# A change to a kernel

A Trainium2 kernel in Tile for eight cores. Each change is traced through the code before it is run; then its result is given, and at the end why.

## The inputs

From the reference program:

~~~python
kernel_name = 'mk_adj_resnorm_d4_adj_256_89f9fb'
~~~

The reference program's inputs, by name, type and shape, before any split over the cores:

~~~text
x: bfloat16 [16, 1024, 256]
adj: bfloat16 [16, 1024, 1024]
L0_gnn_W_q: bfloat16 [256, 256]
L0_gnn_W_k: bfloat16 [256, 256]
L0_gnn_W_v: bfloat16 [256, 256]
L0_gnn_W_e: bfloat16 [8, 1]
L0_gnn_W_o: bfloat16 [256, 256]
L1_gnn_gamma: bfloat16 [256]
L1_gnn_beta: bfloat16 [256]
L1_gnn_W_self: bfloat16 [256, 256]
L1_gnn_W_neigh: bfloat16 [256, 256]
L2_gnn_W_rel: bfloat16 [256, 256]
L2_gnn_b_rel: bfloat16 [256]
L2_gnn_W_root: bfloat16 [256, 256]
L2_gnn_ln_gamma: bfloat16 [256]
L2_gnn_ln_beta: bfloat16 [256]
L3_gnn_eps: bfloat16 [1]
L3_gnn_W1: bfloat16 [256, 512]
L3_gnn_b1: bfloat16 [512]
L3_gnn_W2: bfloat16 [512, 256]
L3_gnn_b2: bfloat16 [256]
~~~

## The kernel

This version passes the check below.

~~~python
from collections import deque
from contextlib import ExitStack
import concourse.bass as bass
from concourse import mybir
from concourse.masks import make_identity
from concourse.replica_groups import get_cc_xor_peer_info
BF = mybir.dt.bfloat16
F32 = mybir.dt.float32
I32 = mybir.dt.int32
ACT = mybir.ActivationFunctionType
ALU = mybir.AluOpType
PSUM = bass.MemoryType.PSUM
BIG = 1e30
EPS = 1e-5
NB, T, D, H, HD = 2, 8, 256, 8, 32
IB = 256
DVE_HEADS = ((), ())
def input_shard_spec():
    ax = ("core_a", "core_b", "hbm")
    return {"x": (ax, None, None), "adj": (ax, None, None)}
def kernel(tc, ins, outs):
    with ExitStack() as es:
        _body(tc, tc.nc, ins, outs, es)
def _body(tc, nc, ins, outs, es):
    nc.scalar.preload_act_table_set("natural_log_exp_and_others")
    const = es.enter_context(tc.tile_pool(name="const", bufs=1))
    sb = es.enter_context(tc.tile_pool(name="sb", bufs=2))
    small = es.enter_context(tc.tile_pool(name="small", bufs=4))
    ps_ = es.enter_context(tc.tile_pool(name="ps", bufs=1, space=PSUM))
    def bank(shape, dt, tag="mm"):
        return ps_.tile(shape, dt, name=tag, tag=tag, bufs={"sc": 5, "mm": 3}[tag])
    xnat = [const.tile([128, T, D], BF, name=f"x0_{b}") for b in range(NB)]
    nat = {}
    def load_x(b):
        nc.sync.dma_start(out=xnat[b][:], in_=ins["x"][b].rearrange("(p t) f -> p t f", t=T))
    def load_adj(b, c):
        nat[b, c] = sb.tile([128, 2, 1024], BF, name="nat", tag="nat", bufs=3)
        nc.sync.dma_start(out=nat[b, c][:], in_=ins["adj"][b].rearrange("(p t) j -> p t j", t=T)[:, 2 * c : 2 * c + 2, :])
    def load_w(name, kt, cols, eng, temp=False):
        w = sb.tile([128, kt, cols], BF, name="P", tag="P", bufs=8) if temp else const.tile([128, kt, cols], BF, name="w_" + name)
        eng.dma_start(out=w[:], in_=ins[name].rearrange("(k p) o -> p k o", p=128))
        return w
    load_x(0)
    we_b = const.tile([128, H], BF, name="we_b")
    nc.scalar.dma_start(out=we_b[:], in_=ins["L0_gnn_W_e"].rearrange("h o -> (o h)").partition_broadcast(128))
    wk, wq = (load_w("L0_gnn_W_" + c, 2, D, nc.scalar, True) for c in "kq")
    load_adj(0, 0)
    wv = load_w("L0_gnn_W_v", 2, D, nc.scalar, True)
    load_adj(0, 1)
    wo = load_w("L0_gnn_W_o", 2, D, nc.sync, True)
    load_adj(0, 2)
    warm = sb.tile([128, 512], BF, name="P", tag="P", bufs=8)
    nc.gpsimd.memset(warm[:], 0.0)
    ident = const.tile([128, 128], BF, name="ident")
    make_identity(nc, ident[:])
    pow2 = const.tile([128, H], F32, name="pow2")
    for h in range(H):
        nc.gpsimd.memset(pow2[:, h : h + 1], float(1 << h))
    eps_t = const.tile([128, 1], F32, name="eps_t")
    nc.gpsimd.memset(eps_t[:], EPS)
    vx = [const.tile([128, T, H, HD + 1], BF, name=f"vx{b}") for b in range(NB)]
    for b in range(NB):
        nc.gpsimd.memset(vx[b][:, :, :, HD : HD + 1], 1.0)
    wef = const.tile([128, H], F32, name="wef")
    neg = const.tile([128, H], F32, name="neg")
    sgn = const.tile([128, H], F32, name="sgn")
    mask = const.tile([128, 1], F32, name="mask")
    maski = const.tile([128, 1], I32, name="maski")
    diag = const.tile([128, H, 128], BF, name="diag")
    def edge_weights():
        nc.vector.tensor_copy(out=wef[:], in_=we_b[:])
        nc.vector.tensor_scalar(out=neg[:], in0=wef[:], scalar1=0.0, scalar2=None, op0=ALU.is_lt)
        nc.vector.tensor_scalar(out=sgn[:], in0=neg[:], scalar1=-2.0, scalar2=1.0, op0=ALU.mult, op1=ALU.add)
        nc.vector.tensor_tensor(out=neg[:], in0=neg[:], in1=pow2[:], op=ALU.mult)
        nc.vector.reduce_sum(out=mask[:], in_=neg[:], axis=mybir.AxisListType.X)
        nc.vector.tensor_copy(out=maski[:], in_=mask[:])
        nc.vector.tensor_tensor(out=wef[:], in0=wef[:], in1=sgn[:], op=ALU.mult)
        nc.vector.tensor_scalar(out=wef[:], in0=wef[:], scalar1=1e-20, scalar2=None, op0=ALU.max)
        nc.vector.tensor_tensor(out=wef[:], in0=wef[:], in1=sgn[:], op=ALU.mult)
        for h in range(H):
            nc.vector.tensor_scalar(out=diag[:, h, :], in0=ident[:], scalar1=wef[:, h : h + 1], scalar2=None, op0=ALU.mult)
    def signs(eng, heads):
        v = eng.value_load(maski[0:1, 0:1], min_val=0, max_val=255)
        return {h: eng.snap((v >> h) & 1, min_val=0, max_val=1) for h in heads}
    wT = {}
    def w_transpose(nm, w, eng, tag="sc"):
        ps = bank([128, 2, D], BF, tag)
        for kt in range(2):
            for ot in range(2):
                nc.tensor.transpose(ps[:, kt, ot * 128 : (ot + 1) * 128], w[:, ot, kt * 128 : (kt + 1) * 128], ident[:])
        wT[nm] = const.tile([128, 2, D], BF, name=f"wT{nm}")
        eng(out=wT[nm][:], in_=ps[:])
    adjT = [const.tile([128, T, 1024], BF, name=f"adjT{b}") for b in range(NB)]
    qT = [const.tile([128, 2, 1024], BF, name=f"qT{b}") for b in range(NB)]
    kT = [const.tile([128, 2, 1024], BF, name=f"kT{b}") for b in range(NB)]
    s_in = [const.tile([128, T], F32, name=f"s_in{b}") for b in range(NB)]
    s_out = [const.tile([128, T], F32, name=f"s_out{b}") for b in range(NB)]
    apn = {}
    for b in range(NB):
        nc.gpsimd.memset(s_out[b][:], 0.0)
    xT = [None] * NB
    def cp(e, out, in_):
        (nc.scalar.copy if e == "A" else nc.vector.tensor_copy)(out=out, in_=in_)
    def x_transpose(b, tag, e):
        xT[b] = sb.tile([128, 2, 1024], BF, name="xT", tag="xT", bufs=1)
        for f in range(2):
            ps = bank([128, 1024], BF, tag)
            for t in range(T):
                nc.tensor.transpose(ps[:, t * 128 : (t + 1) * 128], xnat[b][:, t, f * 128 : (f + 1) * 128], ident[:])
            cp(e[f], xT[b][:, f, :], ps[:])
    def proj(b, nm, hg, ih, tag, e):
        dst = (qT if nm == "q" else kT)[b]
        ps = bank([128, 512], F32, tag)
        sl = slice(ih * 512, (ih + 1) * 512)
        for k in range(2):
            nc.tensor.matmul(ps[:], wT[nm][:, k, hg * 128 : (hg + 1) * 128], xT[b][:, k, sl], start=(k == 0), stop=(k == 1))
        if nm == "k":
            cp(e, dst[:, hg, sl], ps[:])
        elif e == "A":
            nc.scalar.mul(out=dst[:, hg, sl], in_=ps[:], mul=HD**-0.5)
        else:
            nc.vector.tensor_scalar(out=dst[:, hg, sl], in0=ps[:], scalar1=HD**-0.5, scalar2=None, op0=ALU.mult)
    def vproj(b, j2, tag, e):
        ps = bank([128, 2, D], F32, tag)
        for u in range(2):
            for k in range(2):
                jt = j2 * 2 + u
                nc.tensor.matmul(ps[:, u, :], xT[b][:, k, jt * 128 : (jt + 1) * 128], wT["v"][:, k, :], start=(k == 0), stop=(k == 1))
        cp(e, vx[b][:, j2 * 2 : j2 * 2 + 2, :, 0:HD], ps[:].rearrange("p u (h d) -> p u h d", d=HD))
    def adj_T(b, c, u, tag, e):
        ps = bank([128, T, 128], BF, tag)
        for tj in range(T):
            nc.tensor.transpose(ps[:, tj, :], nat[b, c][:, u, bass.DynSlice(tj, 128, T)], ident[:])
        t = 2 * c + u
        cp(e, adjT[b][:, :, t * 128 : (t + 1) * 128], ps[:])
    def adj_mask(b, c, u, pool_an):
        if u == 0:
            apn[b, c] = sb.tile([128, 2, T, IB], BF, name="apn", tag="apn", bufs=2)
        src = adjT[b][:, :, (2 * c + u) * 128 : (2 * c + u + 1) * 128]
        us = slice(u * 128, (u + 1) * 128)
        m = sb.tile([128, T, 128], BF, name="msk", tag="msk", bufs=2)
        nc.vector.tensor_scalar(out=m[:], in0=src, scalar1=0.0, scalar2=-BIG, op0=ALU.is_equal, op1=ALU.mult)
        nc.vector.tensor_tensor(out=apn[b, c][:, 0, :, us], in0=src, in1=m[:], op=ALU.add)
        (nc.gpsimd if pool_an else nc.vector).tensor_tensor(out=apn[b, c][:, 1, :, us], in0=src, in1=m[:], op=ALU.subtract)
    def pool_sum(dst, src, n, length):
        t = sb.tile([128, 1024], F32, name="tree", tag="tree", bufs=1)
        v = t[:, 0 : n * length // 2].rearrange("p (n l) -> p n l", n=n)
        half = length // 2
        nc.gpsimd.tensor_tensor(out=v, in0=src[:, :, 0:half], in1=src[:, :, half:length], op=ALU.add)
        while half > 2:
            half //= 2
            nc.gpsimd.tensor_tensor(out=v[:, :, 0:half], in0=v[:, :, 0:half], in1=v[:, :, half : 2 * half], op=ALU.add)
        nc.gpsimd.tensor_tensor(out=dst, in0=v[:, :, 0], in1=v[:, :, 1], op=ALU.add)
    def degrees(b, c):
        pool_sum(s_in[b][:, 2 * c : 2 * c + 2], nat[b, c][:], 2, 1024)
        z = small.tile([128, T], F32, name="dg", tag="dg")
        pool_sum(z[:], adjT[b][:, :, c * 256 : (c + 1) * 256], T, 256)
        nc.gpsimd.tensor_tensor(out=s_out[b][:], in0=z[:], in1=s_out[b][:], op=ALU.add)
    def inv_sqrt(dst, sg, n):
        z = small.tile([128, n], F32, name="z", tag=f"z{n}")
        nc.vector.tensor_scalar(out=z[:], in0=dst, scalar1=0.0, scalar2=None, op0=ALU.is_equal)
        nc.vector.tensor_tensor(out=dst, in0=dst, in1=z[:], op=ALU.add)
        nc.vector.tensor_scalar(out=z[:], in0=z[:], scalar1=-sg, scalar2=sg, op0=ALU.mult, op1=ALU.add)
        yield
        nc.scalar.activation(out=dst, in_=dst, func=ACT.Ln)
        nc.scalar.activation(out=dst, in_=dst, func=ACT.Exp, scale=-0.5)
        yield
        nc.vector.tensor_tensor(out=dst, in0=dst, in1=z[:], op=ALU.mult)
    att = {}
    rs = [const.tile([128, 4, 2, 2, 4], F32, name=f"rs{b}") for b in range(NB)]
    def attention(b):
        pend = deque()
        def av(n):
            while len(pend) > n:
                ib, hg, jp, r, p, acc = pend.popleft()
                for u in range(2):
                    for it in range(2):
                        first = jp == 0 and u == 0 and r == 0 and it == 0
                        last = jp == 3 and u == 1 and r == 3 and it == 1
                        if first:
                            acc.append(bank([128, 2, 4, HD + 1], F32, "mm"))
                        nc.tensor.matmul(acc[0][:, it, r, :], p[:, u, it * 128 : (it + 1) * 128], vx[b][:, jp * 2 + u, hg * 4 + r, :],
                                         start=first, stop=last, skip_group_check=True)
                if jp == 3 and r == 3:
                    w = rs[b][:, ib, hg, :, :]
                    nc.vector.reciprocal(out=w, in_=acc[0][:, :, :, HD])
                    nc.vector.tensor_tensor(out=att[b, ib][:, :, hg * 128 : (hg + 1) * 128].rearrange("p t (h d) -> p t h d", d=HD),
                                            in0=acc[0][:, :, :, 0:HD], in1=w.unsqueeze(3).to_broadcast([128, 2, 4, HD]), op=ALU.mult)
        for ib in range(4):
            isl = slice(ib * IB, (ib + 1) * IB)
            att[b, ib] = sb.tile([128, 2, D], BF, name="att", tag="att", bufs=3)
            for hg in range(2):
                acc = []
                for jp in range(4):
                    j0 = jp * 2
                    lag = len(pend)
                    sc = [None] * 4
                    def bias(r, sel):
                        return apn[b, ib][:, bass.ds(sel[hg * 4 + r], 1), j0 : j0 + 2, :].rearrange("p o j i -> p (o j) i")
                    for r in range(4):
                        sc[r] = bank([128, 2, IB], F32, "sc")
                        if r not in DVE_HEADS[b]:
                            nc.tensor.matmul(sc[r][:], diag[:, hg * 4 + r, :], bias(r, sel_pe), start=True, stop=False, skip_group_check=True)
                        if r < 3:
                            lag -= 1
                            av(max(lag, 2))
                    for u in range(2):
                        for r in range(4):
                            nc.tensor.matmul(sc[r][:, u, :], kT[b][32 * r : 32 * r + 32, hg, (j0 + u) * 128 : (j0 + u + 1) * 128],
                                             qT[b][32 * r : 32 * r + 32, hg, isl], start=(u == 0 and r in DVE_HEADS[b]), stop=(u == 1),
                                             tile_position=(32 * r, 0), skip_group_check=True)
                    av(2)
                    for r in range(4):
                        h = hg * 4 + r
                        if r in DVE_HEADS[b]:
                            nc.vector.scalar_tensor_tensor(out=sc[r][:], in0=bias(r, sel_dve), scalar=wef[:, h : h + 1], in1=sc[r][:], op0=ALU.mult, op1=ALU.add)
                    for r in range(4):
                        p = sb.tile([128, 2, IB], BF, name="P", tag="P", bufs=8)
                        nc.scalar.activation(out=p[:], in_=sc[r][:], func=ACT.Exp)
                        pend.append((ib, hg, jp, r, p, acc))
                    yield
        av(0)
        yield
    def ln(y, xo, xh=None):
        n = 2 if xh is None else 4
        st = small.tile([128, 2, 6], F32, name="st", tag="st")
        mv = small.tile([128, 2, 2], F32, name="mv", tag="mv")
        ve = small.tile([128, 4], F32, name="ve", tag="ve")
        nmr = small.tile([128, 2], F32, name="nmr", tag="nmr")
        for u in range(2):
            nc.vector.bn_stats(out=st[:, u, :], in_=y[:, u, :])
            nc.vector.bn_aggr(out=mv[:, u, :], in_=st[:, u, :])
        nc.vector.tensor_scalar(out=ve[:, 0:2], in0=mv[:, :, 1], scalar1=EPS, scalar2=None, op0=ALU.add)
        if xh is not None:
            nc.vector.reciprocal(out=ve[:, 2:4], in_=ve[:, 0:2])
            nc.vector.tensor_tensor(out=ve[:, 2:4], in0=ve[:, 2:4], in1=mv[:, :, 1], op=ALU.mult)
            nc.vector.tensor_scalar(out=ve[:, 2:4], in0=ve[:, 2:4], scalar1=EPS, scalar2=None, op0=ALU.add)
        yield
        nc.scalar.activation(out=ve[:, 0:n], in_=ve[:, 0:n], func=ACT.Ln)
        nc.scalar.activation(out=ve[:, 0:n], in_=ve[:, 0:n], func=ACT.Exp, scale=-0.5)
        yield
        nc.vector.scalar_tensor_tensor(out=nmr[:], in0=mv[:, :, 0], scalar=-1.0, in1=ve[:, 0:2], op0=ALU.mult, op1=ALU.mult)
        for u in range(2):
            nc.vector.tensor_scalar(out=xo[:, u, :], in0=y[:, u, :], scalar1=ve[:, u : u + 1], scalar2=nmr[:, u : u + 1], op0=ALU.mult, op1=ALU.add)
        if xh is not None:
            for u in range(2):
                nc.vector.tensor_scalar(out=xh[:, u, :], in0=xo[:, u, :], scalar1=ve[:, 2 + u : 3 + u], scalar2=None, op0=ALU.mult)
    class Lazy(dict):
        def __init__(self, tag, shape, bufs):
            self.tag, self.shape, self.bufs = tag, shape, bufs
        def __missing__(self, b):
            self[b] = sb.tile(self.shape, BF, name=self.tag, tag=self.tag, bufs=self.bufs)
            return self[b]
    xs = Lazy("xs", [128, T, D], 2)
    hT = Lazy("hT", [128, 2, 1024], 2)
    us = [Lazy("us", [128, T, D], 3) for _ in range(2)]
    W = {}
    done = set()
    chains = []
    def start(ch):
        next(ch)
        chains.append(ch)
    def tsl(c):
        return slice(2 * c, 2 * c + 2)
    def new(tag, dt, bufs):
        return sb.tile([128, 2, D], dt, name=tag, tag=tag, bufs=bufs)
    def to_T(b, c, src, g, be, e):
        ps = bank([128, 2, 256], BF)
        for f in range(2):
            for u in range(2):
                nc.tensor.transpose(ps[:, f, u * 128 : (u + 1) * 128], src[:, u, f * 128 : (f + 1) * 128], ident[:])
        for f in range(2):
            dst = hT[b][:, f, c * 256 : (c + 1) * 256]
            if e == "A":
                nc.scalar.activation(out=dst, in_=ps[:, f, :], func=ACT.Identity, scale=g[:, f : f + 1], bias=be[:, f : f + 1])
            else:
                nc.vector.tensor_scalar(out=dst, in0=ps[:, f, :], scalar1=g[:, f : f + 1], scalar2=be[:, f : f + 1], op0=ALU.mult, op1=ALU.add)
    def weight_mm(ps, b, c, w, start=True, stop=True):
        for u in range(2):
            t = 2 * c + u
            for k in range(2):
                nc.tensor.matmul(ps[:, u, :], hT[b][:, k, t * 128 : (t + 1) * 128], w[:, k, :], start=start and k == 0, stop=stop and k == 1)
    def post(b, c):
        ps = bank([128, 2, 256], BF)
        for f in range(2):
            for u in range(2):
                nc.tensor.transpose(ps[:, f, u * 128 : (u + 1) * 128], att[b, c][:, u, f * 128 : (f + 1) * 128], ident[:])
        aT = sb.tile([128, 2, 256], BF, name="aT", tag="aT")
        nc.vector.tensor_copy(out=aT[:], in_=ps[:])
        isq = inv_sqrt(s_in[b][:, 2 * c : 2 * c + 2], 1.0, 2)
        next(isq)
        yield -0.3
        ps = bank([128, 2, D], F32)
        for u in range(2):
            for k in range(2):
                nc.tensor.matmul(ps[:, u, :], aT[:, k, u * 128 : (u + 1) * 128], wT["o"][:, k, :], start=(k == 0), stop=(k == 1))
        y, xh = new("y", F32, 3), new("xh", BF, 3)
        nc.vector.tensor_tensor(out=y[:], in0=ps[:], in1=xnat[b][:, tsl(c), :], op=ALU.add)
        next(isq)
        l = ln(y, xs[b][:, tsl(c), :], xh)
        next(l)
        yield -0.55
        yield -0.01
        next(l)
        next(isq, None)
        yield -0.05
        next(l, None)
        yield -0.05
        to_T(b, c, xh, W["g1"], W["be1"], "D")
        yield -0.3
        ps = bank([128, 2, D], F32)
        weight_mm(ps, b, c, W["wn"])
        for u in range(2):
            t = 2 * c + u
            nc.vector.tensor_scalar(out=us[0][b][:, t, :], in0=ps[:, u, :], scalar1=s_in[b][:, t : t + 1], scalar2=None, op0=ALU.mult)
        done.add(("post", b, c))
        yield -0.55
    def chain1(b, c, ps, w):
        for u in range(2):
            t = 2 * c + u
            nc.vector.scalar_tensor_tensor(out=w[:, u, :], in0=ps[:, u, :], scalar=s_out[b][:, t : t + 1], in1=w[:, u, :], op0=ALU.mult, op1=ALU.add)
        yield
        yield
        a = new("a", F32, 2)
        nc.scalar.activation(out=a[:], in_=w[:], func=ACT.Abs)
        nc.scalar.activation(out=a[:], in_=a[:], func=ACT.Exp, scale=-1.0)
        nc.scalar.activation(out=a[:], in_=a[:], func=ACT.Ln, bias=1.0)
        nc.vector.scalar_tensor_tensor(out=w[:], in0=w[:], scalar=0.0, in1=xs[b][:, tsl(c), :], op0=ALU.max, op1=ALU.add)
        yield
        y, xh = new("y", F32, 3), new("xh", BF, 3)
        nc.vector.tensor_tensor(out=y[:], in0=w[:], in1=a[:], op=ALU.add)
        l = ln(y, xs[b][:, tsl(c), :], xh)
        next(l)
        yield
        yield
        next(l)
        yield
        next(l, None)
        yield
        to_T(b, c, xh, W["g2"], W["be2"], "A")
        yield
        ps = bank([128, 2, D], F32)
        weight_mm(ps, b, c, W["wrel"])
        nc.scalar.copy(out=us[1][b][:, tsl(c), :], in_=ps[:])
        done.add(("l1", b, c))
    def chain2(b, c, ps):
        y, xx = new("y", F32, 3), new("xx", BF, 2)
        nc.vector.tensor_scalar(out=xx[:], in0=xs[b][:, tsl(c), :], scalar1=2.0, scalar2=None, op0=ALU.mult)
        nc.vector.scalar_tensor_tensor(out=y[:], in0=ps[:], scalar=0.0, in1=xx[:], op0=ALU.max, op1=ALU.add)
        l = ln(y, xs[b][:, tsl(c), :])
        next(l)
        yield
        yield
        next(l)
        yield
        next(l, None)
        done.add(("l2", b, c))
    def chain3(b, c, ps):
        y = new("y", F32, 3)
        nc.vector.tensor_tensor(out=y[:], in0=ps[:], in1=xs[b][:, tsl(c), :], op=ALU.add)
        l = ln(y, xs[b][:, tsl(c), :])
        next(l)
        yield
        yield
        next(l)
        yield
        next(l, None)
        done.add(("l3", b, c))
        gather(b, c)
    def all_done(*key):
        return all(key + (c,) in done for c in range(4))
    def layers(b):
        while not all_done("post", b):
            yield 0
        isq = inv_sqrt(s_out[b][:], -1.0, T)
        next(isq)
        yield -0.05
        next(isq)
        yield -0.05
        next(isq, None)
        for c in range(4):
            w = new("w", F32, 4)
            ps = bank([128, 2, D], F32)
            weight_mm(ps, b, c, W["wsum"])
            nc.scalar.copy(out=w[:], in_=ps[:])
            yield 0.55
            ps = bank([128, 2, D], F32)
            for u in range(2):
                t = 2 * c + u
                for jt in range(T):
                    nc.tensor.matmul(ps[:, u, :], adjT[b][:, jt, t * 128 : (t + 1) * 128], us[0][b][:, jt, :], start=(jt == 0), stop=(jt == T - 1))
                if u == 1:
                    start(chain1(b, c, ps, w))
                yield 1.05
        while not all_done("l1", b):
            yield 0
        for c in range(4):
            ps = bank([128, 2, D], F32)
            for u in range(2):
                t = 2 * c + u
                nc.tensor.matmul(ps[:, u, :], one_row[:], W["brel"][:], start=True, stop=False)
                for k in range(2):
                    nc.tensor.matmul(ps[:, u, :], hT[b][:, k, t * 128 : (t + 1) * 128], W["wroot"][:, k, :], start=False, stop=False)
                for jt in range(T):
                    nc.tensor.matmul(ps[:, u, :], adjT[b][:, jt, t * 128 : (t + 1) * 128], us[1][b][:, jt, :], start=False, stop=(jt == T - 1))
                if u == 1:
                    start(chain2(b, c, ps))
                yield 1.45
        while not (all_done("l2", b) and (b == 0 or all_done("l3", 0))):
            yield 0
        x3 = xs[b]
        h3 = sb.tile([128, 2, 1024], BF, name="h3", tag="xT", bufs=1)
        hid = {}
        def agg(ih, f):
            ps = bank([128, 512], F32)
            for jt in range(T):
                nc.tensor.matmul(ps[:], x3[:, jt, f * 128 : (f + 1) * 128], adjT[b][:, jt, ih * 512 : (ih + 1) * 512], start=(jt == 0), stop=False)
                if jt == 3:
                    yield 1.05
            for u in range(4):
                nc.tensor.matmul(ps[:, u * 128 : (u + 1) * 128], x3[:, ih * 4 + u, f * 128 : (f + 1) * 128], W["eident"][:], start=False, stop=(u == 3))
            cp("AD"[f], h3[:, f, ih * 512 : (ih + 1) * 512], ps[:])
            yield 1.35
        def hidden(ih, m):
            if m == 0:
                hid[ih] = sb.tile([128, 4, 512], BF, name="hid", tag="hid", bufs=1)
            isl = slice(ih * 512, (ih + 1) * 512)
            ps = bank([128, 512], F32)
            for k in range(2):
                nc.tensor.matmul(ps[:], W["w1"][:, k, m * 128 : (m + 1) * 128], h3[:, k, isl], start=(k == 0), stop=(k == 1))
            if m % 2 == 0:
                nc.scalar.activation(out=hid[ih][:, m, :], in_=ps[:], func=ACT.Relu, bias=W["b1"][:, m : m + 1])
            else:
                nc.vector.tensor_scalar(out=hid[ih][:, m, :], in0=ps[:], scalar1=W["b1"][:, m : m + 1], scalar2=0.0, op0=ALU.add, op1=ALU.max)
        def final(c):
            ps = bank([128, 2, D], F32)
            for u in range(2):
                nc.tensor.matmul(ps[:, u, :], one_row[:], W["b2"][:], start=True, stop=False)
                for m in range(4):
                    nc.tensor.matmul(ps[:, u, :], hid[c // 2][:, m, ((2 * c + u) % 4) * 128 : ((2 * c + u) % 4 + 1) * 128], W["w2"][:, m, :], start=False, stop=(m == 3))
            start(chain3(b, c, ps))
        for args in ((0, 0), (0, 1), (1, 0)):
            yield from agg(*args)
        for m in range(4):
            hidden(0, m)
            yield 0.55
        yield from agg(1, 1)
        for c in range(2):
            final(c)
            yield 1.3
        for m in range(4):
            hidden(1, m)
            yield 0.55
        for c in range(2, 4):
            final(c)
            yield 1.3
    dst = outs[0].rearrange("(r b) (p t) f -> b r p t f", b=NB, t=T)
    land = nc.dram_tensor("land", [NB, 4, 8, 128, 2 * D], BF)
    E = mybir.EngineType
    cc = es.enter_context(tc.collective(replica_groups=[list(range(8))], shared_outs=[land[:]], sems=8))
    entered = []
    def gather(b, c):
        mine = xs[b][:, tsl(c), :]
        recv = cc.sems[4 * b + c]
        for arm in tc.SwitchCoreId([E.Pool, E.SP], n=128):
            rank = arm.logical % 8
            if rank:
                to = get_cc_xor_peer_info(arm.logical, rank)
                cc.remote_dma(land[b, c, rank], mine.rearrange("p t f -> p (t f)"), remote_sem=recv, pid=to.peer_pid, routing_id=to.peer_routing_id, dma_engine_mask=to.peer_dma_mask)
            else:
                n = sum(bin(get_cc_xor_peer_info(arm.logical + r, r).peer_dma_mask).count("1") for r in range(1, 8))
                nc.sync.dma_start(out=dst[b][0, :, tsl(c), :], in_=mine)
                if not entered:
                    cc.wait_entry_barrier(synchronizes=[land[:]])
                cc.wait_inc(recv, n, acquire=[land[b, c]])
                nc.sync.dma_start(out=dst[b][1:8, :, tsl(c), :], in_=land[b, c, 1:8].rearrange("r p (t f) -> r p t f", f=D))
        entered.append(1)
    one_row = const.tile([128, 128], BF, name="one_row")
    def load_rest():
        load_x(1)
        W["wn"], W["ws"] = load_w("L1_gnn_W_neigh", 2, D, nc.gpsimd), load_w("L1_gnn_W_self", 2, D, nc.gpsimd)
        def load_vec(name, kt):
            v = const.tile([128, kt], BF, name="v_" + name)
            nc.gpsimd.dma_start(out=v[:], in_=ins[name].rearrange("(k p) -> p k", p=128))
            vf = const.tile([128, kt], F32, name="vf_" + name)
            nc.gpsimd.tensor_copy(out=vf[:], in_=v[:])
            return vf
        W["g1"], W["be1"] = load_vec("L1_gnn_gamma", 2), load_vec("L1_gnn_beta", 2)
        W["wsum"] = const.tile([128, 2, D], BF, name="wsum")
        nc.gpsimd.tensor_tensor(out=W["wsum"][:], in0=W["ws"][:], in1=W["wn"][:], op=ALU.add)
        W["wrel"], W["wroot"] = load_w("L2_gnn_W_rel", 2, D, nc.gpsimd), load_w("L2_gnn_W_root", 2, D, nc.gpsimd)
        W["w1"], W["w2"] = load_w("L3_gnn_W1", 2, 512, nc.gpsimd), load_w("L3_gnn_W2", 4, D, nc.gpsimd)
        W["g2"], W["be2"] = load_vec("L2_gnn_ln_gamma", 2), load_vec("L2_gnn_ln_beta", 2)
        W["b1"] = load_vec("L3_gnn_b1", 4)
        for key, name in (("b2", "L3_gnn_b2"), ("brel", "L2_gnn_b_rel")):
            W[key] = const.tile([128, D], BF, name=key)
            nc.gpsimd.memset(W[key][:], 0.0)
            nc.gpsimd.dma_start(out=W[key][0:1, :], in_=ins[name][:].unsqueeze(0))
        nc.gpsimd.memset(one_row[:], 0.0)
        nc.gpsimd.memset(one_row[0:1, :], 1.0)
        epsb = const.tile([128, 1], BF, name="epsb")
        nc.gpsimd.dma_start(out=epsb[:], in_=ins["L3_gnn_eps"][:].partition_broadcast(128))
        eps1 = const.tile([128, 1], F32, name="eps1")
        nc.gpsimd.tensor_scalar(out=eps1[:], in0=epsb[:], scalar1=1.0, scalar2=None, op0=ALU.add)
        W["eident"] = const.tile([128, 128], BF, name="eident")
        nc.gpsimd.tensor_scalar(out=W["eident"][:], in0=ident[:], scalar1=eps1[:], scalar2=None, op0=ALU.mult)
    E = mybir.EngineType
    order = ExitStack()
    order.enter_context(tc.manual_schedule(engines={E.PE, E.Activation, E.DVE, E.Pool}))
    for _ in range(11):
        ps = bank([128, 512], F32, "mm")
        nc.tensor.matmul(ps[:], warm[:, 0:128], warm[:], start=True, stop=True)
    edge_weights()
    x_transpose(0, "sc", "DA")
    w_transpose("k", wk, nc.scalar.copy)
    w_transpose("q", wq, nc.vector.tensor_copy)
    proj(0, "k", 0, 0, "sc", "A")
    proj(0, "q", 0, 0, "sc", "D")
    for u in range(2):
        adj_T(0, 0, u, "sc", "A")
        adj_mask(0, 0, u, False)
    proj(0, "k", 0, 1, "sc", "A")
    w_transpose("v", wv, nc.scalar.copy)
    sel_pe = signs(nc.tensor, range(H))
    dve_h = set(DVE_HEADS[0]) | set(DVE_HEADS[1])
    sel_dve = signs(nc.vector, [h for h in range(H) if h % 4 in dve_h])
    vproj(0, 0, "mm", "A")
    vproj(0, 1, "mm", "A")
    proj(0, "q", 1, 0, "mm", "D")
    proj(0, "k", 1, 0, "mm", "A")
    vproj(0, 2, "mm", "A")
    vproj(0, 3, "mm", "D")
    proj(0, "k", 1, 1, "mm", "D")
    degrees(0, 0)
    load_rest()
    load_adj(0, 3)
    def after(step, gen):
        while state["step"] < step:
            yield 0
        yield from gen
    def unit(cost, fn, *a):
        fn(*a)
        yield cost
    def prep_chunk(b, c):
        for u in range(2):
            adj_T(b, c, u, "mm", "D")
            yield 0.55
            adj_mask(b, c, u, False)
            if u:
                degrees(b, c)
                n = 4 * b + c + 3
                if n < 8:
                    load_adj(n // 4, n % 4)
            yield 0.05
    def rest0():
        yield from unit(0.55, proj, 0, "q", 0, 1, "mm", "D")
        yield from unit(0.55, proj, 0, "q", 1, 1, "mm", "D")
        yield from unit(0.3, w_transpose, "o", wo, nc.vector.tensor_copy, "mm")
    def prep_x1():
        yield from unit(1.05, x_transpose, 1, "mm", "DD")
        for nm in "kq":
            for hg in range(2):
                for ih in range(2):
                    yield from unit(0.55, proj, 1, nm, hg, ih, "mm", "D")
        for j2 in range(4):
            yield from unit(0.55, vproj, 1, j2, "mm", "D")
    state = {"step": 0}
    tasks = [after(8 * (4 * b + c - 1), prep_chunk(b, c)) for b in range(NB) for c in range(4) if b + c] + [rest0()]
    tasks += [after(8 * (4 * b + c + 1) + 2, post(b, c)) for b in range(NB) for c in range(4)]
    tasks += [after(6, prep_x1()), layers(0)]
    def tick(budget):
        for ch in list(chains):
            if next(ch, "end") == "end":
                chains.remove(ch)
        left = budget
        for t in list(tasks):
            while left > 0:
                c = next(t, None)
                if c is None:
                    tasks.remove(t)
                    break
                left -= abs(c)
                if c <= 0:
                    break
        return left
    credit = 0.0
    for b in range(NB):
        for g, _ in enumerate(attention(b)):
            state["step"] = 32 * b + min(g + 1, 32)
            credit = min(credit + (0.7, 1.3)[b], 1.6)
            credit = tick(credit)
    state["step"] = 100
    order.close()
    with tc.manual_schedule(engines={E.PE}):
        tasks.insert(0, layers(1))
        while tasks or chains:
            tick(0.5)
~~~

## The check

Each version is built for the chip and then run in the instruction-level simulator with its race detector on. The run must end, and the outputs must be finite and agree with the reference within bounds. A version can fail by a data race, a semaphore race, a deadlock, NaN or inf, wrong values, a read of memory that it has not written, or a refusal by the build. The simulator fills memory that was never written with NaN and refuses most reads of bytes that still belong to an earlier tile. Tile gives a tile its slot at its first write; tiles of one tag take their slots in the order in which the code first writes them, while other ready work may be reordered; a deadlock over slots is found when the kernel is built. The race detector takes semaphore waits and drains, with what follows from them, as order. Queue order serves between TensorE's matmuls and transposes, except in the row-tile case below; on another engine it does not order a compute instruction's write after an earlier compute instruction's read, whatever the distance. It also counts as data races, when nothing orders them, two engines on one PSUM bank and 32-partition quadrant, reads included; two matmuls from different row tiles of one tiling mode into one bank and quadrant; and two Pool instructions in which different Q7 cores both read or both write the same 16 partitions, the cores being counted from each operand's start partition. A wait on an engine's compute instruction covers its earlier compute instructions. Most reads of SBUF or PSUM bytes last written under another tensor's name are refused, padding included.

## Change 1, to the kernel above

~~~diff
--- before.py
+++ after.py
@@ -12,6 +12,7 @@
 PSUM = bass.MemoryType.PSUM
 BIG = 1e30
 EPS = 1e-5
+SAFE = 1e25
 NB, T, D, H, HD = 2, 8, 256, 8, 32
 IB = 256
 DVE_HEADS = ((), ())
@@ -167,6 +168,9 @@
         yield
         nc.vector.tensor_tensor(out=dst, in0=dst, in1=z[:], op=ALU.mult)
     att = {}
+    ones = const.tile([128, 1], BF, name="ones")
+    nc.gpsimd.memset(ones[:], 1.0)
+    flag = [const.tile([1, 1], I32, name=f"flag{b}") for b in range(NB)]
     rs = [const.tile([128, 4, 2, 2, 4], F32, name=f"rs{b}") for b in range(NB)]
     def attention(b):
         pend = deque()
@@ -280,14 +284,14 @@
             t = 2 * c + u
             for k in range(2):
                 nc.tensor.matmul(ps[:, u, :], hT[b][:, k, t * 128 : (t + 1) * 128], w[:, k, :], start=start and k == 0, stop=stop and k == 1)
-    def post(b, c):
+    def post(b, c, again=False):
         ps = bank([128, 2, 256], BF)
         for f in range(2):
             for u in range(2):
                 nc.tensor.transpose(ps[:, f, u * 128 : (u + 1) * 128], att[b, c][:, u, f * 128 : (f + 1) * 128], ident[:])
         aT = sb.tile([128, 2, 256], BF, name="aT", tag="aT")
         nc.vector.tensor_copy(out=aT[:], in_=ps[:])
-        isq = inv_sqrt(s_in[b][:, 2 * c : 2 * c + 2], 1.0, 2)
+        isq = iter((1, 2)) if again else inv_sqrt(s_in[b][:, 2 * c : 2 * c + 2], 1.0, 2)
         next(isq)
         yield -0.3
         ps = bank([128, 2, D], F32)
@@ -315,6 +319,62 @@
             nc.vector.tensor_scalar(out=us[0][b][:, t, :], in0=ps[:, u, :], scalar1=s_in[b][:, t : t + 1], scalar2=None, op0=ALU.mult)
         done.add(("post", b, c))
         yield -0.55
+    def out_of_range(b):
+        ok = small.tile([128, 64], F32, name="ok", tag="ok", bufs=1)
+        cnt = small.tile([128, 1], F32, name="cnt", tag="cnt", bufs=1)
+        cntb = small.tile([128, 1], BF, name="cntb", tag="cntb", bufs=1)
+        r = rs[b][:].rearrange("p a b c d -> p (a b c d)")
+        nc.vector.tensor_scalar(out=ok[:], in0=r, scalar1=1.0 / SAFE, scalar2=None, op0=ALU.is_ge)
+        nc.vector.scalar_tensor_tensor(out=ok[:], in0=r, scalar=SAFE, in1=ok[:], op0=ALU.is_le, op1=ALU.mult)
+        nc.vector.reduce_sum(out=cnt[:], in_=ok[:], axis=mybir.AxisListType.X)
+        nc.vector.tensor_copy(out=cntb[:], in_=cnt[:])
+        ps = bank([128, 1], F32)
+        nc.tensor.matmul(ps[0:1, :], cntb[:], ones[:], start=True, stop=True)
+        nc.vector.tensor_scalar(out=flag[b][:], in0=ps[0:1, :], scalar1=128.0 * 64 - 0.5, scalar2=None, op0=ALU.is_lt)
+    def exact_attention(b, c):
+        att[b, c] = sb.tile([128, 2, D], BF, name="att", tag="att", bufs=3)
+        for u in range(2):
+            t = 2 * c + u
+            an = sb.tile([128, 1024], BF, name="an", tag="an", bufs=1)
+            nc.sync.dma_start(out=an[:], in_=ins["adj"][b].rearrange("(p t) j -> p t j", t=T)[:, t, :])
+            av = an[:].rearrange("p (q j) -> p j q", j=T)
+            m = sb.tile([128, T, 128], BF, name="am", tag="am", bufs=1)
+            nc.vector.tensor_scalar(out=m[:], in0=av, scalar1=0.0, scalar2=-BIG, op0=ALU.is_equal, op1=ALU.mult)
+            for h in range(H):
+                hg, r = h // 4, h % 4
+                sc = sb.tile([128, T, 128], F32, name="as", tag="as", bufs=1)
+                for jh in range(2):
+                    ps = bank([128, 4, 128], F32, "sc")
+                    nc.tensor.matmul(ps[:], qT[b][32 * r : 32 * r + 32, hg, t * 128 : (t + 1) * 128], kT[b][32 * r : 32 * r + 32, hg, jh * 512 : (jh + 1) * 512],
+                                     start=True, stop=True, tile_position=(32 * r, 0))
+                    sl = slice(4 * jh, 4 * jh + 4)
+                    nc.vector.scalar_tensor_tensor(out=sc[:, sl, :], in0=av[:, sl, :], scalar=wef[:, h : h + 1], in1=ps[:], op0=ALU.mult, op1=ALU.add)
+                nc.vector.tensor_tensor(out=sc[:], in0=sc[:], in1=m[:], op=ALU.add)
+                mx = small.tile([128, 2], F32, name="mx", tag="mx")
+                nc.vector.reduce_max(out=mx[:, 0:1], in_=sc[:].rearrange("p a b -> p (a b)"), axis=mybir.AxisListType.X)
+                nc.vector.tensor_scalar(out=mx[:, 0:1], in0=mx[:, 0:1], scalar1=-1.0, scalar2=None, op0=ALU.mult)
+                p = sb.tile([128, T, 128], BF, name="ap", tag="ap", bufs=1)
+                nc.scalar.activation(out=p[:], in_=sc[:], func=ACT.Exp, bias=mx[:, 0:1], accum_out=mx[:, 1:2])
+                nc.vector.reciprocal(out=mx[:, 1:2], in_=mx[:, 1:2])
+                ps = bank([128, T, 128], BF, "sc")
+                for jt in range(T):
+                    nc.tensor.transpose(ps[:, jt, :], p[:, jt, :], ident[:])
+                pT = sb.tile([128, T, 128], BF, name="apT", tag="apT", bufs=1)
+                nc.vector.tensor_copy(out=pT[:], in_=ps[:])
+                ps = bank([128, HD], F32, "sc")
+                for jt in range(T):
+                    nc.tensor.matmul(ps[:], pT[:, jt, :], vx[b][:, jt, h, 0:HD], start=(jt == 0), stop=(jt == T - 1))
+                nc.vector.tensor_scalar(out=att[b, c][:, u, h * HD : (h + 1) * HD], in0=ps[:], scalar1=mx[:, 1:2], scalar2=None, op0=ALU.mult)
+    def guard(b):
+        out_of_range(b)
+        for _ in range(3):
+            yield -0.05
+        bad = nc.values_load(flag[b][0:1, 0:1], min_val=0, max_val=1)
+        with tc.If(bad > 0):
+            for c in range(4):
+                exact_attention(b, c)
+                for _ in post(b, c, True):
+                    pass
     def chain1(b, c, ps, w):
         for u in range(2):
             t = 2 * c + u
@@ -372,6 +432,7 @@
     def layers(b):
         while not all_done("post", b):
             yield 0
+        yield from guard(b)
         isq = inv_sqrt(s_out[b][:], -1.0, T)
         next(isq)
         yield -0.05
~~~

### Trace

1. The diff in order.
 - `SAFE = 1e25` is a constant.
 - `ones` is [128,1] bf16, memset by Pool. `flag0`/`flag1` are [1,1] int32 in the const pool.
 - `post` takes `again`; if set, `isq` becomes `iter((1, 2))`.
 - `out_of_range(b)` adds small tags `ok`, `cnt`, `cntb`, one "mm" bank, and the write of `flag[b]`.
 - `exact_attention(b, c)` allocates again from tag `att` (3 slots), adds `an`, `am`, `as`, `ap`, `apT` (1 slot each) and `mx` (4), and uses "sc" banks.
 - `guard(b)` loads the flag and opens a `tc.If` over four exact chunks and four repeated posts.
 - `layers(b)` runs `guard(b)` before inverting `s_out`.

2. SBUF space, as 12 KiB is added. Const per partition:
 - `xnat` 8192, `vx` 8448, `adjT` 32768, `qT`+`kT` 16384, `wT` 4096, `diag` 2048.
 - Layer weights with the two bias rows 10240.
 - `ident`, `one_row`, `eident` 768; `rs` 512; the rest, padded to 32 B, about 768. The sum is 84224.
 
 Pool sb: `nat` 12288, `P` 8192, `xT` 4096, `apn` 16384, `msk` 4096, `tree` 4096, `att` 3072, `xs` 8192, `hT` 8192, `us` 12288, `aT` 2048, `y` 6144, `xh` 3072, `a` 4096, `w` 4096, `xx` 2048, `hid` 4096, which is 106496. Pool small is about 1024. The old total is 191744.
 
 New: `an` 2048 + `am` 2048 + `as` 4096 + `ap` 2048 + `apT` 2048 = 12288. The small ones are 32+64+256+32+32+128 = 544. The new total is 204576, against about 208 KiB usable per the Trainium skill's SBUF page. It fits with 8416 B spare. PSUM stays at 5 + 3 = 8 banks.

3. Is all of `rs[b]` written before `out_of_range` reads it? Its shape [128,4,2,2,4] flattens to 64, the width of `ok`. `nc.vector.reciprocal(out=w, ...)` writes 16 numbers per `ib`, in two `hg` halves. The guard runs only after `all_done("post", b)`, and post(0,3) starts at step 34, while the final `av(0)` of attention(0) is emitted by step 32. For b=1, post(1,3) starts at step 66, so only once step is 100. All 64 columns are written under the same name.

4. Is the flag arithmetic right? A good row gives `cnt` = 64, exact in bf16. The matmul has `cntb` [128,1] stationary and `ones` [128,1] moving, K=128, M=1, output `ps[0:1, :]`, one fp32. The sum is 8192, and `is_lt` 8191.5 gives 0. 1e-25 and 1e25 are both normal fp32. The int32 output lies in SBUF and the PSUM input is a single one, which VectorE may read. `ones` is written by Pool earlier in the code. With reciprocals of ordinary softmax denominators the flag is 0. The input draw is not printed, but either branch is meant to give the same result.

5. Does `values_load` read `flag[b]` before it lands? It is a tracked tile read placed after the DVE write, so Tile adds the wait. `signs` already does the same kind of load from `maski` on PE. The bounds 0..1 match.

6. `isq` when `again`: post calls `next(isq)`, `next(isq)`, `next(isq, None)`. `iter((1, 2))` supplies two values and then the default, so no StopIteration escapes. `s_in` is already inverted, so a second inversion would have been wrong; this skips it. y, xs, hT and us[0] are all rewritten from `xnat` and the new `att`, and nothing accumulates. `s_out` is inverted after the guard.

7. Can the `att` slots lock at guard(0)? Post(0,3) runs from step 34, so the guard falls roughly between steps 36 and 48. Live then are att[1,0] and perhaps att[1,1]. post(1,0) starts at step 42 and stands before `layers(0)` in `tasks`, so its first transposes release att[1,0] early. At least one slot is left; within the If, att[0,0] is written, read by the transposes of post and released before att[0,1] is written. For guard(1) every att[1,c] has been consumed.

8. "mm" banks at the guard: one open `acc` from attention(1), plus for guard(1) possibly the one that `layers(0)` holds over `yield 1.05` in `agg` or between its `u` halves. `out_of_range` and `post` take theirs one after another, each read before the next. Post holds none over a yield. 1 + 1 + 1 = 3 bounds it. "sc": attention yields after all four Exp reads are issued, so all five are releasable in emitted order. Nothing inside the If needs a release that comes after it.

9. `y` (3 slots) at guard(1), with chain2 or chain3 of b=0 open over the If: a chain started in tick n-3 finishes in the chain phase of tick n, before `layers(1)` runs, so those of n-2 and n-1 remain. That is 2, and the repeated post takes the third, releasing it before the next `c`. `xh` is similar in chain1, `aT` has 2 slots and no other user. `P` is not allocated inside the If, so the pending P tiles do no harm.

10. Operands in `exact_attention`. Score matmul: stationary `qT[32r:32r+32, hg, 128 cols]`, moving `kT[32r:32r+32, hg, 512 cols]`, tile position (32r,0), output 4×128 fp32 = 2048 B, one bank. The output is shaped [128,4,128] while the moving side is [32,512]: would the builder want equal shapes? The element counts agree; the printed lines do not show a stricter check. Transposes write bf16, 8×128×2 = 2048 B, a bank. The value product is pT [128,128] with `vx[..., 0:HD]`, N=32. The DVE op has `av` in SBUF and `ps` in PSUM, one PSUM input. `accum_out` and the bias are fp32.

11. Row tiles: successive heads use different row tiles, and a bank is reused only after the DVE has read the previous contents, which waits for that matmul. A later matmul into it waits for that read, so row tiles never meet in one bank unordered.

12. Index order, should the branch be taken: the token is p*8+t and `kT` column jt*128+q is token q*8+jt. `"p (q j) -> p j q"` picks column q*8+j of `an`, the same token. Rows t of `(p t)` match `qT` columns t*128+p. Scores carry HD**-0.5 from `qT`. `mx` subtracts the maximum and the sum is positive. The branch is right too.

13. Control flow: both paths of the If contain only local work; no `gather` or collective is in it, so cores that branch differently still send and wait alike. `sel_pe` was snapped before the If and stays valid. `an` is loaded by the SP queue from DRAM, which nobody writes. How `tc.If` and `manual_schedule` combine is not printed; Tile treats the If as a unit, and every tile it needs has its earlier users ahead of it.

14. Weighing: no certain fault was met. Residual risks are the shape form of the score matmul and the If under a manual schedule. The riskiest new access is the reuse of `att` slots inside the If while attention(1) is running; it is closed by post(1,0) coming earlier in `tasks` and by each repeated post consuming its tile first. The forecast is that the version should build and give the old results with the branch not taken.

Verdict before the run: it passes the check (chance of passing: 73 in 100).

### Result

The version deadlocked.

~~~text
concourse.bass_interp.DeadlockException: Deadlock detected!
Tile mm_3457 (needed by I-2887, BassTileConditionalBlock from kernel.py::373) is waiting for a slot of tag 'mm' (without tag= or offset=, a tile's tag is its name) of pool 'ps' (bufs=3); only 1 of that tag's slots is held (by mm_2732), but this control-flow block can't start until as many are free as its body uses.
If the tiles on a line above must be live at the same time, raise bufs= for their tag or give some of them another tag.
Core 0, ins I-5357, InstTensorScalarPtr from kernel.py::162 deadlocked waiting for instruction I-2887, BassTileConditionalBlock from kernel.py::373 to start in instruction I-5357
Core 0, ins I-5358, InstTensorTensor from kernel.py::163 deadlocked waiting for instruction I-5357, InstTensorScalarPtr from kernel.py::162 to complete in instruction I-5358
Core 0, ins I-5359, InstTensorScalarPtr from kernel.py::164 deadlocked waiting for instruction I-5357, InstTensorScalarPtr from kernel.py::162 to complete in instruction I-5359
Core 0, ins I-5359, InstTensorScalarPtr from kernel.py::164 deadlocked waiting for instruction I-5358, InstTensorTensor from kernel.py::163 to complete in instruction I-5359
Core 0, ins I-5361, InstMatmult from kernel.py::207 deadlocked waiting for instruction I-5299, InstMatmult from kernel.py::366 to start in instruction I-5361
Core 0, ins I-5361, InstMatmult from kernel.py::207 deadlocked waiting for instruction I-2887, BassTileConditionalBlock from kernel.py::373 to start in instruction I-5361
Core 0, ins I-5362, InstMatmult from kernel.py::186 deadlocked waiting for instruction I-5361, InstMatmult from kernel.py::207 to start in instruction I-5362
Core 0, ins I-5363, InstMatmult from kernel.py::186 deadlocked waiting for instruction I-5362, InstMatmult from kernel.py::186 to start in instruction I-5363
[cut]
~~~

## Trying a fix

The conditional block at line 373 cannot start until as many `mm` slots are free as its body uses; `mm_2732` holds one of three. Each repeated `post`, with `to_T`, takes four `mm` banks one after another. Step 8 counted only one of them live. At guard(0), attention(1) always has pending value products, so its `acc` is likely `mm_2732`: its remaining matmuls follow the If in the fixed PE order, and the block waits for them. Calling `post` inside `tc.If` set this off. `att` has the same slip (the If versus `att[1, ib]`), and so have `aT`, `y`, `xh` and `ln`'s small tiles, which an unfinished post or chain may hold. The block needs tags whose users all end before it: `sc` for banks, as its Exp reads are already emitted, and private SBUF tags. Moving the guard would still meet an open `acc`.

~~~diff
--- before.py
+++ after.py
@@ -226,10 +226,10 @@
         av(0)
         yield
-    def ln(y, xo, xh=None):
+    def ln(y, xo, xh=None, pre=""):
         n = 2 if xh is None else 4
-        st = small.tile([128, 2, 6], F32, name="st", tag="st")
-        mv = small.tile([128, 2, 2], F32, name="mv", tag="mv")
-        ve = small.tile([128, 4], F32, name="ve", tag="ve")
-        nmr = small.tile([128, 2], F32, name="nmr", tag="nmr")
+        st = small.tile([128, 2, 6], F32, name=pre + "st", tag=pre + "st")
+        mv = small.tile([128, 2, 2], F32, name=pre + "mv", tag=pre + "mv")
+        ve = small.tile([128, 4], F32, name=pre + "ve", tag=pre + "ve")
+        nmr = small.tile([128, 2], F32, name=pre + "nmr", tag=pre + "nmr")
         for u in range(2):
             nc.vector.bn_stats(out=st[:, u, :], in_=y[:, u, :])
@@ -269,6 +269,6 @@
     def new(tag, dt, bufs):
         return sb.tile([128, 2, D], dt, name=tag, tag=tag, bufs=bufs)
-    def to_T(b, c, src, g, be, e):
-        ps = bank([128, 2, 256], BF)
+    def to_T(b, c, src, g, be, e, tag="mm"):
+        ps = bank([128, 2, 256], BF, tag)
         for f in range(2):
             for u in range(2):
@@ -286,21 +286,22 @@
                 nc.tensor.matmul(ps[:, u, :], hT[b][:, k, t * 128 : (t + 1) * 128], w[:, k, :], start=start and k == 0, stop=stop and k == 1)
     def post(b, c, again=False):
-        ps = bank([128, 2, 256], BF)
+        tag, pre = ("sc", "again_") if again else ("mm", "")
+        ps = bank([128, 2, 256], BF, tag)
         for f in range(2):
             for u in range(2):
                 nc.tensor.transpose(ps[:, f, u * 128 : (u + 1) * 128], att[b, c][:, u, f * 128 : (f + 1) * 128], ident[:])
-        aT = sb.tile([128, 2, 256], BF, name="aT", tag="aT")
+        aT = sb.tile([128, 2, 256], BF, name=pre + "aT", tag=pre + "aT", bufs=1 if again else 2)
         nc.vector.tensor_copy(out=aT[:], in_=ps[:])
         isq = iter((1, 2)) if again else inv_sqrt(s_in[b][:, 2 * c : 2 * c + 2], 1.0, 2)
         next(isq)
         yield -0.3
-        ps = bank([128, 2, D], F32)
+        ps = bank([128, 2, D], F32, tag)
         for u in range(2):
             for k in range(2):
                 nc.tensor.matmul(ps[:, u, :], aT[:, k, u * 128 : (u + 1) * 128], wT["o"][:, k, :], start=(k == 0), stop=(k == 1))
-        y, xh = new("y", F32, 3), new("xh", BF, 3)
+        y, xh = new(pre + "y", F32, 1 if again else 3), new(pre + "xh", BF, 1 if again else 3)
         nc.vector.tensor_tensor(out=y[:], in0=ps[:], in1=xnat[b][:, tsl(c), :], op=ALU.add)
         next(isq)
-        l = ln(y, xs[b][:, tsl(c), :], xh)
+        l = ln(y, xs[b][:, tsl(c), :], xh, pre)
         next(l)
         yield -0.55
@@ -311,7 +312,7 @@
         next(l, None)
         yield -0.05
-        to_T(b, c, xh, W["g1"], W["be1"], "D")
+        to_T(b, c, xh, W["g1"], W["be1"], "D", tag)
         yield -0.3
-        ps = bank([128, 2, D], F32)
+        ps = bank([128, 2, D], F32, tag)
         weight_mm(ps, b, c, W["wn"])
         for u in range(2):
@@ -333,5 +334,5 @@
         nc.vector.tensor_scalar(out=flag[b][:], in0=ps[0:1, :], scalar1=128.0 * 64 - 0.5, scalar2=None, op0=ALU.is_lt)
     def exact_attention(b, c):
-        att[b, c] = sb.tile([128, 2, D], BF, name="att", tag="att", bufs=3)
+        att[b, c] = sb.tile([128, 2, D], BF, name="again_att", tag="again_att", bufs=1)
         for u in range(2):
             t = 2 * c + u
~~~

The If body then allocates only `sc` banks, whose readers are all emitted before it, and tags that nothing outside it uses. The new tiles take 1024 for `att`, 1024 for `aT`, 2048 for `y`, 1024 for `xh` and 640 for the small ones, 5760 bytes against 8416 spare by step 2. Remaining risks are registers for the loaded flag, an If under a manual schedule, and a later fault that the deadlock hid. Chance of passing: 77 in 100.

The patched version was refused by the build.

~~~text
ValueError: Not enough space for pool "small" with 2.0625 kb per partition, max_allocated=0 in MemoryType.SB. There was 0.5 kb per partition left
Pool allocated at kernel.py:29
~~~

### A second try, on top of the first

The first patch fell short on space: the build refuses it, and whether the deadlock is gone has not been tested. The message says that pool `small` needs 2.0625 KiB, 2112 bytes, with 0.5 KiB left, so 1600 are missing. The 2112 agree with the code: 1024 from the original tags, 448 from change 1 and 640 from the `again_` tags. Step 2's spare of 8416 was therefore too high for the rest; where its sum errs, the message does not show. The patch's `again_aT`, `again_y` and `again_xh` take 4096 bytes of `sb`. They need no bytes of their own: `exact_attention` has finished with `an`, `as` and `ap` when the repeated `post` writes, and those tags have users only inside the If. `again_att` lives across both and keeps its slot.

~~~diff
--- before.py
+++ after.py
@@ -291,5 +291,6 @@
             for u in range(2):
                 nc.tensor.transpose(ps[:, f, u * 128 : (u + 1) * 128], att[b, c][:, u, f * 128 : (f + 1) * 128], ident[:])
-        aT = sb.tile([128, 2, 256], BF, name=pre + "aT", tag=pre + "aT", bufs=1 if again else 2)
+        ta, ty, tx = ("ap", "as", "an") if again else ("aT", "y", "xh")
+        aT = sb.tile([128, 2, 256], BF, name=ta, tag=ta, bufs=1 if again else 2)
         nc.vector.tensor_copy(out=aT[:], in_=ps[:])
         isq = iter((1, 2)) if again else inv_sqrt(s_in[b][:, 2 * c : 2 * c + 2], 1.0, 2)
@@ -300,5 +301,5 @@
             for k in range(2):
                 nc.tensor.matmul(ps[:, u, :], aT[:, k, u * 128 : (u + 1) * 128], wT["o"][:, k, :], start=(k == 0), stop=(k == 1))
-        y, xh = new(pre + "y", F32, 1 if again else 3), new(pre + "xh", BF, 1 if again else 3)
+        y, xh = new(ty, F32, 1 if again else 3), new(tx, BF, 1 if again else 3)
         nc.vector.tensor_tensor(out=y[:], in0=ps[:], in1=xnat[b][:, tsl(c), :], op=ALU.add)
         next(isq)
~~~

`sb` shrinks by 4096 bytes, so 4608 are left where `small` needs 2112. Each shared slot is at least as large as its new tile: 2048 for `an` and `ap`, 4096 for `as`. The uses alternate in code order, and each tile is read out before the next one of its tag is written, so one slot suffices. The deadlock cure is untested; registers or the If under a manual schedule may still fail. Chance of passing: 75 in 100.

The patched version passed the check.

The run confirms that the `mm` deadlock and the space refusal are gone. It tested the SBUF tags only together, shows nothing of whether the branch is taken, and was not on a chip. The patch cures the fault, keeping the guard. "Moving the guard would still meet an open `acc`" is false: after attention(1)'s final `av(0)` none is open, though the guard would come later. Pending products alone open no `acc`; consumed ones do.

## Why change 1 failed

A control-flow block needs its slots at its entry, for its whole body and not tile by tile. The rule comes from the first message; the code supplies the order. Before the change each bank was taken on its own at this point, so one free slot let the next one follow.

The second run adds a rule: a new tag without `offset=` takes bytes of its own for as long as its pool is open, here the whole kernel, even where its tiles never live beside another tag's.

On a chip. The build stops while the instructions are being ordered, so no program exists and nothing reaches a chip.

The trace in hindsight. Step 8 allowed for the accumulator but gave the wrong count: "1 + 1 + 1 = 3 bounds it". It assumed that the body's banks recycle one at a time, so that one free slot would do. Step 13 noted that Tile treats the If as a unit but did not apply this to slots. Its "every tile it needs has its earlier users ahead of it" overlooks a holder whose later users come after the block.

From the second of the 32 in-loop yields on, six P tiles are pending at each yield, so 4k - 6 have been consumed at yield k. That is never a multiple of 16, so an accumulator is open each time. The message counts one held slot, and the value products of line 186 wait behind the block, so `mm_2732` is that accumulator. Step 8's "Nothing inside the If needs a release that comes after it" is therefore false.

Step 8 also gave `guard(1)` an accumulator of `attention(1)`, although `layers(1)` starts after that loop ends. Steps 7 and 9 reasoned tile by tile in the same way: "At least one slot is left" and "the repeated post takes the third". With four `att` and four `y` tiles in the body, all three slots of each would be wanted. Step 9's "`aT` has 2 slots and no other user" holds at `guard(1)`, where every ordinary `post` is over, but it leaves out `guard(0)`, where an ordinary `post(1, c)` may hold its `aT` tile over `yield -0.3`. The patched version gives these tiles other tags inside the block; none of this was run separately.

Step 2's spare of 8416 bytes was 4256 too high. With the first patch it would leave 2656, but the refusal shows 1600 missing. Its count for `small` holds. Of the error, 4096 bytes are the tag `w`: `new("w", F32, 4)` takes four slots of 2048 bytes, 8192 and not 4096. The message does not show where the other 160 lie.

To carry over. When a `tc.If` is placed among other work, count for each pool tag the slots its whole body uses, up to `bufs`, and add those held at its entry by tiles that the body does not use and whose last use is ordered after the block. If the sum, with each tile counted once, exceeds `bufs`, the block cannot start, even where the body would recycle one slot. When the cure is a separate tag, first look for one used only inside the block whose tile is already finished with, since a new tag costs SBUF.
